# A change to a kernel

A Trainium2 kernel in Tile for eight cores. Each change is traced through the code before it is run; then its result is given, and at the end why.

## The inputs

From the reference program:

~~~python
kernel_name = 'mk_decoder_postln_d1_seqx_r4_2cbf70'
~~~

The reference program's inputs, by name, type and shape, before any split over the cores:

~~~text
x: bfloat16 [32, 256, 256]
ctx_1024: bfloat16 [32, 77, 256]
L0_attn_time_decay: bfloat16 [256]
L0_attn_time_first: bfloat16 [256]
L0_attn_time_mix_k: bfloat16 [1, 1, 256]
L0_attn_time_mix_v: bfloat16 [1, 1, 256]
L0_attn_time_mix_r: bfloat16 [1, 1, 256]
L0_attn_Wk: bfloat16 [256, 256]
L0_attn_Wv: bfloat16 [256, 256]
L0_attn_Wr: bfloat16 [256, 256]
L0_attn_Wo: bfloat16 [256, 256]
L0_xattn_Wq: bfloat16 [256, 256]
L0_xattn_Wk: bfloat16 [256, 256]
L0_xattn_Wv: bfloat16 [256, 256]
L0_xattn_Wo: bfloat16 [256, 256]
L0_xattn_q_norm_w: bfloat16 [16]
L0_xattn_k_norm_w: bfloat16 [16]
L0_ffn_w_gate: bfloat16 [1024, 256]
L0_ffn_w_up: bfloat16 [1024, 256]
L0_ffn_w_down: bfloat16 [256, 1024]
~~~

## The kernel

This version passes the check below. Parts that the changes do not touch are left out, as marked.

~~~python
from contextlib import ExitStack
import ml_dtypes
import numpy as np
import concourse.bass as bass
from concourse import mybir
DT = mybir.dt
AF = mybir.ActivationFunctionType
OP = mybir.AluOpType
AX = mybir.AxisListType
BF, F16, F32 = DT.bfloat16, DT.float16, DT.float32
CORE = ("core_a", "core_b", "hbm")
NB, T, C, S, H, D = 4, 256, 256, 77, 16, 16
NT = NB * T
INNER = 1024
MAGIC = 1536.0
NEG = -1.0e38
# ... lines 17 to 22 stand in the diff
    blk = np.zeros((128, 128), np.float32)
    hm = np.zeros((128, 8), np.float32)
    for o in range(128):
        blk[(o // 16) * 16:(o // 16) * 16 + 16, o] = 1.0 / D
        hm[o, o // 16] = 1.0
    onesblk = np.zeros((128, 5, 128), np.float32)
    neg = np.zeros((16, 2, 640), np.float32)
    hr = np.zeros((128, 5, 8), np.float32)
    for j in range(5):
        for p in range(JC[j]):
            h = (128 * j + p) // S
# ... lines 34 to 44 left out
    kc, ks = trig(S, 1000.0)
# ... lines 46 to 55 left out
class Plan:
    def __init__(self, engines):
        self.tasks, self.engines = [], engines
    def add(self, eng, ns, fn, deps=(), take=(), give=()):
        self.tasks.append((eng, ns, fn, tuple(deps), tuple(take), tuple(give)))
        return len(self.tasks) - 1
    def trace(self, order):
        for code in order or range(0, 4 * len(self.tasks), 4):
            eng, _, fn = self.tasks[code // 4][:3]
            if isinstance(eng, tuple):
                fn(self.engines[eng[code % 4]])
            else:
                fn()
ORDER = []
def kernel(tc, ins, outs):
    nc = tc.nc
    V, A, G, PE, SP = nc.vector, nc.scalar, nc.gpsimd, nc.tensor, nc.sync
    tabs = {}
    views = {}
    for nm, grp, dt_ in zip(("c1", "cf", "c2"), _tables(), (ml_dtypes.bfloat16, np.float32, ml_dtypes.bfloat16)):
        o = 0
        for k, a in grp.items():
            views[k] = (nm, o, a.shape[1])
            o += a.shape[1]
        tabs[nm] = (nc.inline_tensor(np.concatenate(list(grp.values()), 1).astype(dt_), name="tab_" + nm), o)
    with (
        nc.allow_low_precision(reason="bf16 intermediates"),
        tc.sbuf_pool(name="const", bufs=1) as cp,
        tc.sbuf_pool(name="work", bufs=2) as wp,
# ... lines 85 to 99 stand in the diff
            src = src[0, 0, :] if nm.startswith("time_mix") else src[:]
            (A if i in (0, 3) else G).dma_start(out=vrow[i][:], in_=src.rearrange("(a p) -> a p", p=128))
        idt = {}
        def diag(nm, val, dt_):
            t = cp.tile([128, 128], dt_, name=nm)
            G.memset(t[:], val)
            G.affine_select(t[:], t[:], [[1, 128]], OP.is_equal, 0.0, base=0, channel_multiplier=-1)
            idt[nm] = t
        load_vec(0, "time_mix_k")
        load_vec(3, "time_decay")
        A.preload_act_table_set("natural_log_exp_and_others")
# ... lines 111 to 118 left out
        for nm, dt_, np_ in (("c1", BF, 128), ("cf", F32, 128), ("c2", BF, 16)):
            t = cp.tile([np_, tabs[nm][1]], dt_, name="t_" + nm)
            tiles[nm] = t
        def K(name, a=0, n=None, p=128):
            if name in idt:
                return idt[name][0:p, a:128 if n is None else a + n]
            nm, b, w = views[name]
            return tiles[nm][0:p, b + a:b + a + (w if n is None else n)]
        xT = cp.tile([128, 2, NT], BF, name="xT")
        xf = ins["x"][:, :, :].rearrange("b t c -> (b t) c")
        def load_x(half):
            SP.dma_start_transpose(out=xT[:, :, 512 * half:512 * half + 512], in_=xf[512 * half:512 * half + 512, :])
# ... lines 131 to 140 left out
        for nm in ("cf", "c1"):
# ... lines 142 to 147 left out
        for nm in ("Wk", "Wv", "Wq", "Wo"):
# ... lines 149 to 189 left out
        add = plan.add
        here = {}
        for nm, ns in (("Wk", 3200), ("x0", 4400), ("Wv", 5200), ("Wr", 6300), ("x1", 7900), ("cf", 8300), ("c1", 9700),
                       ("cx", 10300), ("xWk", 10700), ("xWv", 11900), ("xWq", 13000), ("xWo", 14200), ("Wo", 15300), ("nw", 17500),
                       ("gate", 18800), ("up", 20900), ("down", 23000)):
            here[nm] = add("load " + nm, ns, lambda: None)
# ... lines 196 to 198 left out
        A.activation(wdec[:], vf[:, 3, :], AF.Exp)
        V.tensor_scalar(wdec[:], wdec[:], -1.0, None, OP.mult)
# ... lines 201 to 203 left out
        for i in range(4):
            G.memset(pbuf[i][:, :, 0:1], NEG)
            G.memset(aab[i][:, 0:1], 0.0)
            G.memset(bbb[i][:, 0:1], 0.0)
        yT = cp.tile([128, 2, 2, 512], BF, name="yT")
        mixw, mixed = {}, {}
        def copy(E, out, src):
            (A.copy if E is A else V.tensor_copy)(out, src)
        def shift_down(E, out, src):
            if E is A:
                A.activation(out, src, AF.Identity, bias=negm[:])
            else:
                V.tensor_scalar(out, src, -MAGIC, None, OP.add)
        def scaled(E, out, src, scale):
            if E is A:
                A.activation(out, src, AF.Identity, scale=scale)
            elif E is V:
                V.tensor_scalar(out, src, scale, None, OP.mult)
            else:
                G.tensor_scalar(out, src, scale, 1.0, OP.mult, OP.mult)
        def affine(E, out, src, scale, bias):
            if E is A:
                A.activation(out, src, AF.Identity, scale=scale, bias=bias)
            else:
                E.tensor_scalar(out, src, scale, bias, OP.mult, OP.add)
        def mix_weight(E, key, i, cb, part):
# ... lines 230 to 232 left out
            scaled(E, mixw[key][:, part, cb, :], src[:, cb, :], (om if part else vf)[:, i, cb:cb + 1])
        for i, key in ((0, "k"), (1, "v"), (2, "r")):
            mixed[key] = [add(("DVE", "ACT", "Pool"), (196, 320, 445), lambda E, k=key, i=i, cb=cb, part=part: mix_weight(E, k, i, cb, part),
                              [here["W" + key]]) for part in range(2) for cb in range(2)]
        def project(key, half, cb, ps):
            w_ = mixw[key]
            cs = slice(128 * cb, 128 * cb + 128)
            for kb in range(2):
                mm(ps, w_[:, 0, kb, cs], xT[:, kb, 512 * half:512 * half + 512], kb == 0, False)
            for kb in range(2):
                mm(b2(ps)[:, :, 1:256], w_[:, 1, kb, cs],
# ... lines 244 to 250 stand in the diff
            def sb(nm, dt_=BF):
                t[nm] = rp.tile([128, 512], dt_, name=nm, bufs=bufs(nm))
                return t[nm][:]
            def ps(nm, tag):
# ... lines 255 to 262 stand in the diff
                                     NEG, OP.add, OP.max)
            def peak():
# ... lines 265 to 270 stand in the diff
                mm(b2(t["k"]), K("nident"), P[:, :, 1:257], False, True)
# ... lines 272 to 290 stand in the diff
            ec = add("DVE", 202, lambda: V.tensor_scalar(t["er"][:], t["er"][:], 1e18, None, OP.min), [er])
            sp = add("ACT", 613, lambda: A.activation(sb("spl", F32), t["er"][:], AF.Ln, bias=epsln[:, 2:3]), [ec], take=["spl"], give=[(er, "er")])
            kv = add(("DVE", "Pool"), (335, 1107), lambda E: E.tensor_tensor(sb("kv"), t["e2b"][:], t["vt"][:], OP.mult), [x2, vt], take=["kv"], give=[(x2, "e2b"), (vt, "vt")])
            bs = add("DVE", 1116, lambda: V.tensor_tensor_scan(bb[:, 1:513], t["e1b"][:], t["e2b"][:], 0.0,
                                                               OP.mult, OP.add), [x1, x2], give=[(x1, "e1b"), (x2, "e2b")])
            as_ = add("DVE", 1116, lambda: V.tensor_tensor_scan(aa[:, 1:513], t["e1b"][:], t["kv"][:], 0.0,
                                                                OP.mult, OP.add), [x1, kv], give=[(x1, "e1b"), (kv, "kv")])
            ev = add(("Pool", "DVE"), (1107, 335), lambda E: E.tensor_tensor(sb("ev"), t["e2"][:], t["vt"][:], OP.mult), [e2, vt], take=["ev"], give=[(e2, "e2"), (vt, "vt")])
            de = add(("DVE", "Pool"), (335, 1107), lambda E: E.tensor_tensor(sb("den"), t["e1"][:], bb[:, 0:512], OP.mult), [e1, bs], take=["den"], give=[(e1, "e1")])
            def total():
                ps("dp", "c")
                mm(t["dp"][:], K("ident"), t["e2"][:], True, False)
                mm(t["dp"][:], K("ident"), t["den"][:], False, True)
            dp = add("PE", 525, total, [de, e2], take="c", give=[(e2, "e2"), (de, "den")])
            ld = add("ACT", 478, lambda: A.activation(sb("ld", F32), t["dp"][:], AF.Ln), [dp], give=[(dp, "c")], take=["ld"])
            ls = add(("Pool", "DVE"), (1217, 602), lambda E: E.tensor_tensor(t["ld"][:], t["ld"][:], t["spl"][:], OP.add), [ld, sp], give=[(sp, "spl")])
            rd = add("ACT", 520, lambda: A.activation(sb("rd"), t["ld"][:], AF.Exp, scale=-1.0), [ls], take=["rd"], give=[(ld, "ld")])
            n1 = add(("DVE", "Pool"), (335, 1107), lambda E: E.tensor_tensor(sb("num"), t["e1"][:], aa[:, 0:512], OP.mult), [e1, as_], take=["num"], give=[(e1, "e1")])
            n2 = add(("DVE", "Pool"), (335, 1107), lambda E: E.tensor_tensor(t["num"][:], t["num"][:], t["ev"][:], OP.add), [n1, ev], give=[(ev, "ev")])
            return add(("DVE", "Pool"), (335, 1107), lambda E: E.tensor_tensor(yT[:, half, cb, :], t["num"][:], t["rd"][:], OP.mult),
                       [n2, rd], give=[(n1, "num"), (rd, "rd")])
        def layer_norm(nm, t, lhs, wt, res, deps):
            def proj():
                ps = t["o"] = bank("d", (128, 2, 256))
                for i in range(2):
                    for kb in range(2):
                        mm(ps[:, i, :], lhs(kb, i), wt[:, kb, :], kb == 0, False)
                    for kb in range(2):
                        mm(ps[:, i, 128 * kb:128 * kb + 128], res(kb, i), K("ident"), False, kb == 1)
# ... lines 320 to 328 left out
            def power(E):
                t["r"] = wp.tile([128, 2], F32, name="rstd", bufs=8)
                if E is A:
                    lv = wp.tile([128, 2], F32, name="lnv", bufs=4)
                    A.activation(lv[:], t["var"][:], AF.Ln)
                    A.activation(t["r"][:], lv[:], AF.Exp, scale=-0.5)
                else:
                    G.tensor_tensor(t["r"][:], t["var"][:], mhalf[:, 0:2], OP.pow)
            def shift():
                t["nm"] = wp.tile([128, 2], F32, name="nmr", bufs=8)
                V.scalar_tensor_tensor(t["nm"][:], t["st"][:, :, 0], -1.0, t["r"][:], OP.mult, OP.mult)
# ... lines 340 to 343 left out
            pr = add("PE", 850, proj, deps, take="d")
            mo = add("DVE", 1130, moments, [pr])
            pw = add(*((("Pool", "ACT"), (664, 450)) if nm == "x1n" else (("Pool", "Pool"), (664, 664))), power, [mo])
# ... lines 347 to 349 left out
        def attn_out(b, ys):
            half, o, t = b // 2, 256 * (b % 2), {}
            xn = layer_norm("x1n", t, lambda kb, i: yT[:, half, kb, o + 128 * i:o + 128 * i + 128], wT["attn_Wo"],
                            lambda kb, i: xT[:, kb, 256 * b + 128 * i:256 * b + 128 * i + 128], ys + [here["Wo"]])
            def turn():
                t["t"] = bank("d", (128, 2, 256), BF)
                for cb in range(2):
                    for i in range(2):
                        PE.transpose(t["t"][:, cb, 128 * i:128 * i + 128], t["x"][:, i, 128 * cb:128 * cb + 128],
# ... lines 359 to 373 stand in the diff
            def power_sum():
                t["ss"] = bank("c")
                mm(t["ss"][:, 0:n], K("blk"), t["sq"][:, 0:n], True, True)
            def turned(k, nm, src):
# ... lines 378 to 393 stand in the diff
                       [sm, rq], give=[(r1, "r1"), (rq, "rq")])
        attT = yT
        qrs = [cp.tile([128, 2, 512], BF, name="qr%d" % i) for i in range(2)]
        def queries(half, xs):
            def mats(g):
                def f(k, ps):
                    w_ = (wT["xattn_Wq"], wP["Wq"])[k]
# ... lines 401 to 414 stand in the diff
                    V.tensor_reduce(mxs[:, i, 8 * g:8 * g + 8].rearrange("p (a h) -> p a h", a=2),
                                    ps[:, :, 0:4 * S].rearrange("p a (h s) -> p a h s", h=4), AX.X, OP.max)
            mps = bank("c", (16, 512), BF)
            for i in range(4):
                PE.transpose(mps[:, 128 * i:128 * i + 128], mxs[:, i, :], K("ident"))
            mxT = wp.tile([16, 512], BF, name="mxT")
            V.tensor_copy(mxT[:], mps[:])
            return mxT
        cxT = cp.tile([128, 2, NB, 3, S], BF, name="cxT")
        nws = cp.tile([128, 2, 2], F32, name="nws")
        qcw = cp.tile([128, 2, 256], BF, name="qcw")
        kcw = cp.tile([128, 2, S], BF, name="kcw")
        wP, partner, safe_v = {}, {}, []
        kblk = cp.tile([128, 2, NB, 8, S], BF, name="kblk")
        vx = cp.tile([128, 5, NB, 2, 8, 17], BF, name="vx")
        def tables():
            nps = bank("d", (128, 2, 2))
# ... lines 432 to 436 left out
        def bound():
            wmx = cp.tile([1, 2], F32, name="wmx")
            V.tensor_reduce(wmx[:], nrow[:], AX.X, OP.max, apply_absolute_value=True)
            V.tensor_tensor(wmx[:, 0:1], wmx[:, 0:1], wmx[:, 1:2], OP.mult)
            safe = cp.tile([1, 1], DT.int32, name="safe")
            V.tensor_scalar(safe[:], wmx[:, 0:1], SAFE, None, OP.is_le)
            safe_v.append(safe)
        tmp = {}
        ta = add("PE", 120, lambda: tmp.update(nps=tables()), [here["Wo"], here["nw"]], take="d")
        ta = add("DVE", 80, lambda: weigh_tables(tmp["nps"]), [ta], give=[(ta, "d")])
        weighed = {(nm, k): add(("DVE", "ACT", "Pool"), ns, lambda E, k=k, t=t, nm=nm, w=w: scaled(
            E, t[:, k, :], K(nm + "cs"[k]), nws[:, k, w:w + 1]), [ta])
            for nm, t, w, ns in (("q", qcw, 0, (196, 320, 445)), ("k", kcw, 1, (149, 200, 250))) for k in range(2)}
        bo = add("DVE", 500, bound, [here["nw"]])
        def partners(nm):
            t = cp.tile([128, 32, 2, 8], BF, name="wp_" + nm)
            s_ = wT["xattn_" + nm][:].rearrange("p a (h x e) -> p (a h) x e", x=2, e=8)
            for x_ in range(2):
                G.tensor_copy(t[:, :, x_, :], s_[:, :, 1 - x_, :])
            wP[nm] = t[:].rearrange("p (a h) x e -> p a (h x e)", a=2)
        for nm in ("Wk", "Wq"):
            partner[nm] = add("Pool", 680, lambda nm=nm: partners(nm), [here["x" + nm]])
        cxd = add("Pool", 130, lambda: G.tensor_copy(cx[:, :, 304:308], cx2[:, :, 12:16]), [here["xWk"]])
        cts = [add(("DVE", "Pool", "ACT"), (149, 340, 380), lambda E, cb=cb, r=r: (A.copy if E is A else E.tensor_copy)(
            cxT[:, cb, :, r, :], cx[:, cb, 0:308].rearrange("p (b s) -> p b s", b=NB)), [cxd])
            for cb in range(2) for r in range(3)]
        ready_k, ready_v = [], []
        def keys(g):
            def mats(k, ps):
                w_ = (wT["xattn_Wk"], wP["Wk"])[k]
                for kb in range(2):
                    mm(ps, w_[:, kb, 128 * g:128 * g + 128], cx[:, kb, 0:308], kb == 0, kb == 1)
            def kr():
                tmp["kr", g] = wp.tile([128, NB * S], BF, name="kr")
                return tmp["kr", g][:]
# ... lines 472 to 478 stand in the diff
        keys(1)
        def chunk_values(j, bp):
            nr, (h0, h1), o0 = JC[j], HC[j], (128 * j) % S
            ps = tmp["v", j, bp] = bank("d", (128, 2, 2, h1 - h0, 16))
            for b in range(2):
                for kb in range(2):
                    mm(ps[0:nr, b],
                       cxT[:, kb, 2 * bp + b, :, :].rearrange("p r s -> p (r s)")[:, o0:o0 + nr],
                       wT["xattn_Wv"][:, kb, :].rearrange("p (g h d) -> p g h d", g=2, h=8)[:, :, h0:h1, :],
                       kb == 0, kb == 1)
        def head_mask(j):
            h0, h1 = HC[j]
            return K("ones", 128 * j, 128, JC[j]).rearrange("p (o h c) -> p o h c", o=1, c=16)[:, :, h0:h1, :]
        def mask_values(j, bp):
            nr, (h0, h1) = JC[j], HC[j]
            V.tensor_tensor(vx[0:nr, j, 2 * bp:2 * bp + 2, :, h0:h1, 0:16].rearrange("p b g h d -> p (b g) h d"),
                            tmp["v", j, bp][0:nr].rearrange("p b g h d -> p (b g) h d"),
                            head_mask(j).to_broadcast([nr, 4, h1 - h0, 16]), OP.mult)
        def mask_ones(j):
            nr, (h0, h1) = JC[j], HC[j]
            G.tensor_copy(vx[0:nr, j, :, :, h0:h1, 16:17].rearrange("p b g h d -> p (b g) h d"),
                          head_mask(j)[:, :, :, 0:1].to_broadcast([nr, 8, h1 - h0, 1]))
        vz = add("Pool", 935, lambda: G.memset(vx[:, 0], 0.0), [here["c1"]])
        for j in range(5):
            for bp in range(2):
                p_ = add("PE", 240, lambda j=j, bp=bp: chunk_values(j, bp), cts + [here["xWv"]], take="d")
                ready_v.append(add("DVE", 250, lambda j=j, bp=bp: mask_values(j, bp), [p_, vz], give=[(p_, "d")]))
            ready_v.append(add("Pool", 165, lambda j=j: mask_ones(j), [vz]))
# ... lines 507 to 510 left out
        wg = cp.tile([128, 2, 1024], BF, name="wg")
        wu = cp.tile([128, 2, 1024], BF, name="wu")
        wd = cp.tile([128, 8, 256], BF, name="wd")
        tern = []
        def ternary(i, nm, dst):
            wm = wmean[:, i:i + 1]
            out = dst[:].rearrange("p a c -> p (a c)")
            def abs_sum(q):
                junk = rp.tile([128, 1024], BF, name="junk")
                A.activation(junk[:], flat[nm][:, 1024 * q:1024 * q + 1024], AF.Abs,
                             accum_out=asum[:, 2 * i + q:2 * i + q + 1])
            def mean():
                tmp["m", i] = bank("d", (128, 2))
                mm(tmp["m", i][:], part[:], asum[:, 2 * i:2 * i + 2], True, True)
            def inverse():
                V.tensor_reduce(wm, tmp["m", i][:], AX.X, OP.add)
                V.tensor_scalar(wm, wm, 1e-5, None, OP.max)
                V.reciprocal(winv[:, i:i + 1], wm)
            def snap(E, q):
                if q == 0:
                    tmp["t", i] = rp.tile([128, 2048], F16, name="tern", bufs=1)
                c = slice(1024 * q, 1024 * q + 1024)
                E.tensor_scalar(tmp["t", i][:, c], flat[nm][:, c], winv[:, i:i + 1], MAGIC, OP.mult, OP.add)
            def clip(q):
                c = slice(1024 * q, 1024 * q + 1024)
                V.tensor_scalar(tmp["t", i][:, c], tmp["t", i][:, c], MAGIC + 1.0, MAGIC - 1.0, OP.min, OP.max)
            def store_w(E, q):
                c = slice(1024 * q, 1024 * q + 1024)
                E.tensor_scalar(out[:, c], tmp["t", i][:, c], -MAGIC, 1.0, OP.add, OP.mult)
            sums = [add("ACT", 1090, lambda q=q: abs_sum(q), [here[nm]]) for q in range(2)]
            me = add("PE", 70, mean, sums, take="d")
            iv = add("DVE", 550, inverse, [me], give=[(me, "d")])
            s0 = add(("Pool", "DVE"), (1030, 400), lambda E: snap(E, 0), [iv], take=["tern"])
            sn = [s0, add(("Pool", "DVE"), (1030, 400), lambda E: snap(E, 1), [s0])]
            for q in range(2):
                cl = add("DVE", 335, lambda q=q: clip(q), [sn[q]])
                tern.append(add(("Pool", "DVE"), (1003, 340), lambda E, q=q: store_w(E, q), [cl], give=[(s0, "tern")]))
        part = cp.tile([128, 128], F32, name="part")
        G.memset(part[:], 1.0 / (INNER * C))
        for i, (nm, dst) in enumerate((("gate", wg), ("up", wu), ("down", wd))):
            ternary(i, nm, dst)
        ys = [unit(0, 0), unit(0, 1)]
        ys2 = [unit(1, 0), unit(1, 1)]
        x1s = [attn_out(0, ys), attn_out(1, ys)]
        qd = [queries(0, x1s)]
# ... lines 556 to 570 stand in the diff
                half, ts = b // 2, slice(256 * (b % 2), 256 * (b % 2) + 256)
                qr, o = qrs[half], 256 * (b % 2)
                mxT = None if fast else maxima[half]
                T_ = {}
                ready = qd[half] + ready_k if fast else []
                valued = ready_v if fast else []
                def chunk(ps, g, j):
                    nr = JC[j]
                    kf = kblk[:, g, b, :, :].rearrange("p h s -> p (h s)")
# ... lines 580 to 605 stand in the diff
                    for g in range(2):
                        for j in range(5):
                            nr = JC[j]
                            h0, h1 = HC[j] if j else (0, 8)
                            mm(av[:, 8 * g + h0:8 * g + h1, :], pt[0:nr, g, j, 128 * i:128 * i + 128],
                               vx[0:nr, j, b, g, h0:h1, :], j == 0, j == 4)
                def norm(i):
                    av = T_["av", i]
                    rden = wp.tile([128, 16, 1], F32, name="rden", bufs=8)
                    V.reciprocal(rden[:], av[:, :, 16:17])
                    at = wp.tile([128, 16, 16], BF, name="at", bufs=8)
                    V.tensor_tensor(at[:], av[:, :, 0:16], rden[:].to_broadcast([128, 16, 16]), OP.mult)
                    T_["at", i] = at[:].rearrange("p h d -> p (h d)")
                def flip():
                    T_["t"] = bank("c", (128, 2, 256), BF)
                    for i in range(2):
                        for g in range(2):
                            PE.transpose(T_["t"][:, g, 128 * i:128 * i + 128], T_["at", i][:, 128 * g:128 * g + 128],
                                         K("ident"))
                vs = [add("PE", 500, lambda i=i: value(i), es + valued, take="c", give=[(ss[0], "pt")]) for i in range(2)]
                ns = [add("DVE", 630, lambda i=i: norm(i), [vs[i]], give=[(vs[i], "c")]) for i in range(2)]
                fl = add("PE", 280, flip, ns, take="c")
                at = add(("ACT", "DVE"), (478, 335), lambda E: copy(E, attT[:, half, :, ts], T_["t"][:]), [fl], give=[(fl, "c")])
                xn = layer_norm("xn2", T_, lambda kb, i: attT[:, half, kb, o + 128 * i:o + 128 * i + 128],
                                wT["xattn_Wo"], lambda kb, i: x1T[:, half, kb, o + 128 * i:o + 128 * i + 128],
                                [at] + ([here["xWo"]] if fast else []))
                def maxabs():
                    am = T_["am"] = wp.tile([128, 2], F32, name="am", bufs=4)
                    V.tensor_reduce(am[:], T_["x"][:], AX.X, OP.max, apply_absolute_value=True)
                    V.tensor_scalar(am[:], am[:], 1e-5, 1.0 / 127.0, OP.max, OP.mult)
# ... lines 636 to 641 left out
                def scales():
# ... lines 643 to 645 left out
                    G.tensor_scalar(T_["gsc"][:], am[:], wmean[:, 0:1], 1.0, OP.mult, OP.mult)
                    G.tensor_scalar(T_["usc"][:], am[:], wmean[:, 1:2], 1.0, OP.mult, OP.mult)
                def turn_x():
                    ps = T_["xp"] = bank("d", (128, 2, 256), F16)
                    for cb in range(2):
                        for i in range(2):
                            PE.transpose(ps[:, cb, 128 * i:128 * i + 128], T_["xq"][:, i, 128 * cb:128 * cb + 128],
# ... lines 653 to 656 left out
                ma = add("DVE", 1010, maxabs, [xn])
                qu = add(("DVE", "ACT", "Pool"), (400, 800, 890), quant, [ma])
                sc = add("Pool", 480, scales, [ma])
                tx = add("PE", 280, turn_x, [qu], take="d")
                ub = add(("ACT", "DVE"), (571, 335), unbias_x, [tx], give=[(tx, "d")])
                fronts[b] = T_, ub, sc
                return es
            def tile(ti, gate):
                F_, ready, scaled = fronts[ti // 2]
# ... lines 666 to 672 stand in the diff
                               w_[:, kb, 512 * n:512 * n + 512], kb == 0, kb == 1)
                def silu():
                    T_["sg"] = late["lp"].tile([128, 1024], BF, name="sg", bufs=3)
                    A.activation(T_["sg"][:], T_["A"][:].rearrange("p a c -> p (a c)"), AF.Silu,
                                 scale=F_["gsc"][:, i:i + 1])
                def copy_up():
# ... lines 679 to 690 stand in the diff
                    V.reciprocal(ah[:, 2:3], ah[:, 1:2])
                def quant(E):
                    T_["hq"] = late["lp"].tile([128, 1024], F16, name="hq", bufs=3)
                    affine(E, T_["hq"][:], T_["hh"][:], T_["ah"][:, 2:3], magic(E))
# ... lines 695 to 706 stand in the diff
                def turn():
                    T_["hp"] = bank("c", (128, 1024), F16)
                    for q in range(8):
                        PE.transpose(T_["hp"][:, 128 * q:128 * q + 128], T_["hq"][:, 128 * q:128 * q + 128], id16[:])
                def unbias(E):
                    T_["hT"] = late["lp"].tile([128, 8, 128], BF, name="hT", bufs=3)
                    shift_down(E, T_["hT"][:].rearrange("p a t -> p (a t)"), T_["hp"][:])
                def down():
                    T_["dp"] = bank("d", (128, 256))
                    for q in range(8):
                        mm(T_["dp"][:], T_["hT"][:, q, :], wd[:, q, :], q == 0, q == 7)
                def residual():
                    T_["z"] = late["lp"].tile([128, 256], F32, name="z", bufs=4)
                    V.scalar_tensor_tensor(T_["z"][:], T_["dp"][:], T_["ah"][:, 3:4], F_["x"][:, i, :],
                                           OP.mult, OP.add)
                def moments():
                    T_["s6"] = late["lp"].tile([128, 6], F32, name="s63", bufs=8)
                    V.bn_stats(T_["s6"][:], T_["z"][:])
                def spread():
                    st = late["lp"].tile([128, 1, 2], F32, name="st3", bufs=8)
# ... lines 727 to 730 left out
                def power():
                    T_["r"] = late["lp"].tile([128, 1], F32, name="rstd1", bufs=8)
                    G.tensor_tensor(T_["r"][:], T_["var"][:], mhalf[:, 0:1], OP.pow)
                def shift(E):
                    T_["nm"] = late["lp"].tile([128, 1], F32, name="nmr1", bufs=8)
                    E.tensor_scalar(T_["nm"][:], T_["st"][:, :, 0], T_["r"][:], -1.0, OP.mult, OP.mult)
                def normalise(E):
                    affine(E, late["osb"][ti][:], T_["z"][:], T_["r"][:], T_["nm"][:])
                tu = add("PE", 540, turn, [qu], take="c", give=[(qu, "hq")])
                ut = add(("ACT", "DVE"), (998, 602), unbias, [tu], take=["hT"], give=[(tu, "c")])
                dn = add("PE", 1060, down, [ut], take="d", give=[(ut, "hT")])
# ... lines 742 to 744 left out
                pw = add("Pool", 505, power, [sp])
                sh = add(("Pool", "DVE"), (255, 130), shift, [pw])
                no = add(("Pool", "ACT"), (527, 480), normalise, [sh], give=[(rz, "z")])
                def send():
                    sem = late["cc"].sems[ti if fast else 0]
                    total[0] += late["cc"].remote_dma_broadcast_einops(late["every"][ti][:], late["osb"][ti][:], remote_sem=sem,
                                                               repeat="R p f -> S p R f")
                    if fast:
                        late["cc"].wait_inc(sem, total[0], acquire=[late["every"][ti][:]])
                        total[0] = 0
# ... lines 755 to 764 stand in the diff
                for b in range(NB):
                    batch(b)
                    tile(2 * b, gate)
                    tile(2 * b + 1, gate)
            return total
        def store(ti):
            SP.dma_start(out=ov[:, :, ti, :], in_=late["every"][ti][:])
        with ExitStack() as scope:
            scope.enter_context(tc.manual_schedule())
            tasks(plan, scope, True)
            plan.trace(ORDER)
        safe = nc.values_load(safe_v[0][:], min_val=0, max_val=1)
        with tc.If(safe < 1):
            maxima = [row_max(0, qrs[0]), row_max(1, qrs[1])]
            with tc.collective(replica_groups=[list(range(8))], shared_outs=[e[:] for e in late["every"]], sems=1) as cc:
                late["cc"] = cc
                plan = Plan(engines)
                add = plan.add
                total = tasks(plan, maxima, False)
                plan.trace(None)
                cc.wait_inc(cc.sems[0], total[0], acquire=[e[:] for e in late["every"]])
                for ti in range(8):
                    store(ti)
~~~

## The check

Each version is built for the chip and then run in the instruction-level simulator with its race detector on. The run must end, and the outputs must be finite and agree with the reference within bounds. A version can fail by a data race, a semaphore race, a deadlock, NaN or inf, wrong values, a read of memory that it has not written, or a refusal by the build. The simulator fills memory that was never written with NaN and refuses most reads of bytes that still belong to an earlier tile. Tile gives a tile its slot at its first write; tiles of one tag take their slots in the order in which the code first writes them, while other ready work may be reordered; a deadlock over slots is found when the kernel is built.

## Change 1, to the kernel above

~~~diff
--- before.py
+++ after.py
@@ -17,6 +17,7 @@
 JC = [128, 128, 128, 128, 104]
 HC = [(128 * j // 77, (128 * j + JC[j] - 1) // 77 + 1) for j in range(5)]
 SAFE = 10.0
+FOLDED = (1, 2, 3, 4, 5)
 def input_shard_spec():
     return {"x": (CORE, None, None), "ctx_1024": (CORE, None, None)}
 def _tables():
@@ -85,15 +86,17 @@
         tc.psum_pool(name="ps", bufs=1) as pp,
         ExitStack() as stack,
     ):
-        raw_scope = ExitStack()
+        raw_scope, late = ExitStack(), {}
         rp = raw_scope.enter_context(tc.sbuf_pool(name="raw", bufs=1))
+        pa = raw_scope.enter_context(tc.psum_pool(name="ps_a", bufs=1))
         def mm(out, lhsT, rhs, start, stop):
             return PE.matmul(out, lhsT, rhs, start=start, stop=stop, skip_group_check=True)
         def bank(tag, shape=None, dt=F32):
-            big = tag in "AB"
-            if shape is None:
-                shape = (128, 2, 512) if big else (128, 512)
-            return pp.tile(list(shape), dt, tag=tag, bufs=1 if big else 2, name="ps" + tag)
+            if tag == "A":
+                pool, n = (late["pa"], 2) if late else (pa, 4)
+            else:
+                pool, n = pp, 2
+            return pool.tile(list(shape or (128, 512)), dt, tag=tag, bufs=n, name="ps" + tag)
         vrow = [cp.tile([2, 128], BF, name="vrow%d" % i) for i in range(5)]
         def load_vec(i, nm):
             src = ins["L0_attn_" + nm]
@@ -244,7 +247,6 @@
                    b2(xT[:, kb, 512 * half:512 * half + 512])[:, :, 0:255], False, kb == 1)
         def unit(half, cb):
             u, w, i = vf[:, 4, cb:cb + 1], wdec[:, cb:cb + 1], half * 2 + cb
-            ring = "AB"[cb]
             P, aa, bb = pbuf[i], aab[i], bbb[i]
             x_ = here["x%d" % half]
             t = {}
@@ -255,8 +257,7 @@
                 t[nm] = bank(tag)
                 return t[nm][:]
             def pk():
-                ka = ps("ka", ring)
-                t["k"], t["a"] = ka[:, 0, :], ka[:, 1, :]
+                t["k"] = bank("A")[:]
                 project("k", half, cb, t["k"])
             def scan(b):
                 V.tensor_tensor_scan(P[:, b, 1:257], w.to_broadcast([128, 256]), t["k"][:, 256 * b:256 * b + 256],
@@ -265,6 +266,7 @@
                 t["M"] = rp.tile([128, 2, 256], BF, name="M", bufs=2)
                 V.scalar_tensor_tensor(t["M"][:], b2(t["k"]), u, P[:, :, 0:256], OP.add, OP.max)
             def a_step():
+                t["a"] = bank("A")[:]
                 mm(b2(t["a"]), K("ident"), P[:, :, 0:256], True, False)
                 mm(b2(t["a"]), K("nident"), P[:, :, 1:257], False, True)
             def k_step():
@@ -272,19 +274,19 @@
             def less(which):
                 mm(b2(t[which]), K("ident"), P[:, :, 1:257], False, False)
                 mm(b2(t[which]), K("nident"), t["M"][:], False, True)
-            kp = add("PE", 1060, pk, mixed["k"] + [x_], take=ring)
+            kp = add("PE", 1060, pk, mixed["k"] + [x_], take="A")
             vp = add("PE", 1060, lambda: project("v", half, cb, ps("v", "c")), mixed["v"] + [x_], take="c")
             vt = add(("ACT", "DVE"), (478, 602), lambda E: copy(E, sb("vt"), t["v"][:]), [vp], give=[(vp, "c")], take=["vt"])
             sc = [add("DVE", 582, lambda b=b: scan(b), [kp]) for b in range(2)]
             pm = add("DVE", 663, peak, sc, take=["M"])
-            a1 = add("PE", 525, a_step, sc + [here["c1"]])
+            a1 = add("PE", 525, a_step, sc + [here["c1"]], take="A")
             x1 = add("ACT", 571, lambda: A.activation(sb("e1b", F32), t["a"], AF.Exp, bias=w), [a1], take=["e1b"])
             k1 = add("PE", 262, k_step, [pm])
             x2 = add("ACT", 478, lambda: A.activation(sb("e2b"), t["k"], AF.Exp), [k1], take=["e2b"])
             a2 = add("PE", 525, lambda: less("a"), [x1, pm], give=[(pm, "M")])
-            e1 = add("ACT", 478, lambda: A.activation(sb("e1"), t["a"], AF.Exp), [a2], give=[(kp, ring)], take=["e1"])
+            e1 = add("ACT", 478, lambda: A.activation(sb("e1"), t["a"], AF.Exp), [a2], give=[(a1, "A")], take=["e1"])
             k2 = add("PE", 525, lambda: less("k"), [x2], give=[(pm, "M")])
-            e2 = add("ACT", 571, lambda: A.activation(sb("e2"), t["k"], AF.Exp, bias=u), [k2], give=[(kp, ring)], take=["e2"])
+            e2 = add("ACT", 571, lambda: A.activation(sb("e2"), t["k"], AF.Exp, bias=u), [k2], give=[(kp, "A")], take=["e2"])
             pr = add("PE", 1060, lambda: project("r", half, cb, ps("r", "c")), mixed["r"] + [x_], take="c")
             er = add("ACT", 478, lambda: A.activation(sb("er"), t["r"][:], AF.Exp, scale=-1.0), [pr],
                      give=[(pr, "c")], take=["er"])
@@ -359,15 +361,13 @@
                                      K("ident"))
             tu = add("PE", 280, turn, [xn], take="d")
             return add(("ACT", "DVE"), (478, 335), lambda E: copy(E, x1T[:, half, :, o:o + 256], t["t"][:]), [tu], give=[(tu, "d")])
-        def rope(ring, mats, n, tab, nb, per, out, deps, tabbed):
+        def rope(mats, n, tab, nb, per, out, deps, tabbed):
             t = {}
             def v3(ap):
                 return ap.rearrange("p (b t) -> p b t", b=nb)
             def proj(k):
-                if k == 0:
-                    t["qp"] = bank(ring)
-                    t["q"], t["p"] = t["qp"][:, 0, :], t["qp"][:, 1, :]
-                mats(k, t["qp"][:, k, 0:n])
+                t["qp"[k]] = bank("A")[:]
+                mats(k, t["qp"[k]][:, 0:n])
             def sb(nm, dt_=BF):
                 t[nm] = wp.tile([128, 512], dt_, name=nm, bufs=2)
                 return t[nm][:, 0:n]
@@ -378,16 +378,16 @@
                 V.tensor_tensor(v3(sb(nm)), v3(t[src][:, 0:n]), tab(k).to_broadcast([128, nb, per]), OP.mult)
             d_ = 60 + n * 1.04
             a_ = 150 + n * 0.72
-            p0 = add("PE", n * 1.05, lambda: proj(0), deps, take=ring)
-            p1 = add("PE", n * 1.05, lambda: proj(1), deps + [p0])
-            sq = add("ACT", a_, lambda: A.activation(sb("sq"), t["q"][:, 0:n], AF.Square), [p0], give=[(p0, ring)], take=["sq"])
+            p0 = add("PE", n * 1.05, lambda: proj(0), deps, take="A")
+            p1 = add("PE", n * 1.05, lambda: proj(1), deps, take="A")
+            sq = add("ACT", a_, lambda: A.activation(sb("sq"), t["q"][:, 0:n], AF.Square), [p0], give=[(p0, "A")], take=["sq"])
             ps = add("PE", n * 0.52, power_sum, [sq, here["c1"]], take="c", give=[(sq, "sq")])
             lq = add("ACT", a_ + 50, lambda: A.activation(sb("lq", F32), t["ss"][:, 0:n], AF.Ln, bias=epsln[:, 1:2]), [ps],
                      give=[(ps, "c")], take=["lq"])
             rq = add("ACT", a_, lambda: A.activation(sb("rq"), t["lq"][:, 0:n], AF.Exp, scale=-0.5), [lq],
                      take=["rq"], give=[(lq, "lq")])
-            r1 = add("DVE", d_, lambda: turned(0, "r1", "q"), [p0, weighed[tabbed, 0]], give=[(p0, ring)], take=["r1"])
-            r2 = add("DVE", d_, lambda: turned(1, "r2", "p"), [p1, weighed[tabbed, 1]], give=[(p0, ring)], take=["r2"])
+            r1 = add("DVE", d_, lambda: turned(0, "r1", "q"), [sq, weighed[tabbed, 0]], give=[(p0, "A")], take=["r1"])
+            r2 = add("DVE", d_, lambda: turned(1, "r2", "p"), [p1, weighed[tabbed, 1]], give=[(p1, "A")], take=["r2"])
             sm = add(("Pool", "DVE"), (2.1 * n + 30, 65 + n * 0.53), lambda E: E.tensor_tensor(t["r1"][:, 0:n], t["r1"][:, 0:n], t["r2"][:, 0:n],
                                                                    OP.add), [r1, r2], give=[(r2, "r2")])
             return add(("DVE", "Pool"), (65 + n * 0.53, 2.1 * n + 30), lambda E: E.tensor_tensor(out(), t["r1"][:, 0:n], t["rq"][:, 0:n], OP.mult),
@@ -401,14 +401,14 @@
                     for kb in range(2):
                         mm(ps, w_[:, kb, 128 * g:128 * g + 128], x1T[:, half, kb, :], kb == 0, kb == 1)
                 return f
-            return [rope("AB"[g], mats(g), 512, lambda k: qcw[:, k:k + 1, :], 2, 256, lambda g=g: qrs[half][:, g, :],
+            return [rope(mats(g), 512, lambda k: qcw[:, k:k + 1, :], 2, 256, lambda g=g: qrs[half][:, g, :],
                          xs + [partner["Wq"], here["xWq"]], "q") for g in range(2)]
         def row_max(half, qr):
             mxs = wp.tile([128, 4, 16], BF, name="mxs")
             for i in range(4):
                 b = half * 2 + i // 2
                 for g in range(2):
-                    ps = bank("AB"[g])
+                    ps = bank("A", (128, 2, 512))
                     for q in range(2):
                         mm(ps[:, q, 0:4 * S], qr[:, g, 128 * i:128 * i + 128],
                            kblk[:, g, b, 4 * q:4 * q + 4, :], True, True)
@@ -472,7 +472,7 @@
             def spread(eng, h):
                 eng.tensor_scalar(kblk[:, g, :, h, :], tmp["kr", g][:, :].rearrange("p (b s) -> p b s", b=NB),
                                   K("hm", h, 1), 1.0, OP.mult, OP.mult)
-            done = rope("AB"[g], mats, NB * S, lambda k: kcw[:, k:k + 1, :], NB, S, kr, [partner["Wk"], cxd], "k")
+            done = rope(mats, NB * S, lambda k: kcw[:, k:k + 1, :], NB, S, kr, [partner["Wk"], cxd], "k")
             for h in range(8):
                 ready_k.append(add(("DVE", "Pool"), (209, 489), lambda E, h=h: spread(E, h), [done, here["cf"]]))
         keys(0)
@@ -556,15 +556,14 @@
         x1s = [attn_out(2, ys2), attn_out(3, ys2)]
         qd.append(queries(1, x1s))
         ov = outs[0][:, :, :].rearrange("(r b) (h p) c -> p r (b h) c", r=8, p=128)
-        late = {}
         def go_late(scope):
             raw_scope.close()
+            late["pa"] = stack.enter_context(tc.psum_pool(name="late_ps", bufs=1, reuse_waits="tile"))
             late["lp"] = stack.enter_context(tc.sbuf_pool(name="late", bufs=2, reuse_waits="tile"))
             late["every"] = [late["lp"].tile([128, 8, 256], BF, name="every%d" % k, bufs=1) for k in range(8)]
             late["osb"] = [late["lp"].tile([128, 256], BF, name="osb%d" % k, bufs=1) for k in range(8)]
             late["cc"] = scope.enter_context(
                 tc.collective(replica_groups=[list(range(8))], shared_outs=[e[:] for e in late["every"]], sems=8))
-            A.preload_act_table_set("silu_and_others")
         def tasks(plan, maxima, fast):
             fronts = {}
             def batch(b):
@@ -580,26 +579,29 @@
                     mm(ps, kf[:, 128 * j:128 * j + nr], qr[:, g, ts], True, mxT is None)
                     if mxT is not None:
                         mm(ps, K("neg", 640 * g + 128 * j, nr, 16), mxT[:, ts], False, True)
-                def score(g):
-                    if g == 0:
+                def score(g, p):
+                    if g == 0 and p == 0:
                         T_["pt"] = wp.tile([128, 2, 5, 256], BF, name="pt", bufs=4)
-                    T_[g] = bank("AB"[g], (128, 4, 256))
-                    for j in range(4):
-                        chunk(T_[g][:, j, :], g, j)
+                    T_[g, p] = bank("A", (128, 2, 256))
+                    for j in range(2):
+                        chunk(T_[g, p][:, j, :], g, 2 * p + j)
                 def score_rest():
                     T_[2] = bank("c", (128, 2, 256))
                     for g in range(2):
                         chunk(T_[2][0:104, g, :], g, 4)
-                def exp(g):
-                    if g < 2:
-                        e = A.activation(T_["pt"][:, g, 0:4, :], T_[g][:], AF.Exp)
-                    else:
-                        e = A.activation(T_["pt"][0:104, :, 4, :], T_[2][0:104], AF.Exp)
-                ss = [add("PE", 560, lambda: score(0), ready, take=("A", "pt"))]
-                ss += [add("PE", 560, lambda: score(1), ss, take="B"),
-                       add("PE", 280, score_rest, ss, take="c")]
-                es = [add("ACT", (904, 904, 478)[g], lambda g=g: exp(g), [ss[g]], give=[(ss[g], "ABc"[g])])
-                      for g in range(3)]
+                def exp(g, p):
+                    A.activation(T_["pt"][:, g, 2 * p:2 * p + 2, :], T_[g, p][:], AF.Exp)
+                def exp_rest():
+                    A.activation(T_["pt"][0:104, :, 4, :], T_[2][0:104], AF.Exp)
+                ss, es = [], []
+                for g in range(2):
+                    for p in range(2):
+                        first = g == 0 and p == 0
+                        ss.append(add("PE", 255, lambda g=g, p=p: score(g, p), ready + ss[:1],
+                                      take=("A", "pt") if first else "A"))
+                        es.append(add("ACT", 478, lambda g=g, p=p: exp(g, p), [ss[-1]], give=[(ss[-1], "A")]))
+                ss.append(add("PE", 255, score_rest, ready + ss[:1], take="c"))
+                es.append(add("ACT", 478, exp_rest, [ss[-1]], give=[(ss[-1], "c")]))
                 def value(i):
                     pt = T_["pt"]
                     av = T_["av", i] = bank("c", (128, 16, 17))
@@ -666,7 +668,7 @@
                 i = ti % 2
                 T_ = {}
                 def expand(tag, w_):
-                    T_[tag] = bank(tag)
+                    T_[tag] = bank("A", (128, 2, 512))
                     for n in range(2):
                         for kb in range(2):
                             mm(T_[tag][:, n, :], F_["xqT"][:, kb, 128 * i:128 * i + 128],
@@ -679,12 +681,18 @@
                     T_["ub"] = late["lp"].tile([128, 1024], BF, name="ub", bufs=3)
                     A.activation(T_["ub"][:], T_["B"][:].rearrange("p a c -> p (a c)"), AF.Identity,
                                  scale=F_["usc"][:, i:i + 1])
-                def glu():
-                    T_["hh"] = late["lp"].tile([128, 1024], BF, name="hh", bufs=4)
-                    V.tensor_tensor(T_["hh"][:], T_["sg"][:], T_["ub"][:], OP.mult)
+                def glu(E, h):
+                    if h == 0:
+                        T_["hh"] = late["lp"].tile([128, 1024], BF, name="hh", bufs=4)
+                    c = slice(512 * h, 512 * h + 512)
+                    E.tensor_tensor(T_["hh"][:, c], T_["sg"][:, c], T_["ub"][:, c], OP.mult)
+                def fold():
+                    T_["fo"] = late["lp"].tile([128, 512], BF, name="fo", bufs=3)
+                    G.tensor_tensor(T_["fo"][:], T_["hh"][:, 0:512], T_["hh"][:, 512:1024], OP.abs_max)
                 def maxabs():
                     ah = T_["ah"] = late["lp"].tile([128, 4], F32, name="ah", bufs=8)
-                    V.tensor_reduce(ah[:, 0:1], T_["hh"][:], AX.X, OP.max, apply_absolute_value=True)
+                    V.tensor_reduce(ah[:, 0:1], (T_["fo"] if folded else T_["hh"])[:], AX.X, OP.max,
+                                    apply_absolute_value=True)
                 def step_size():
                     ah = T_["ah"]
                     V.tensor_scalar(ah[:, 1:2], ah[:, 0:1], 1.0 / 127.0, 1e-5 / 127.0, OP.mult, OP.max)
@@ -695,12 +703,18 @@
                 def out_scale():
                     ah = T_["ah"]
                     G.tensor_scalar(ah[:, 3:4], ah[:, 1:2], wmean[:, 2:3], 1.0, OP.mult, OP.mult)
-                gp = add("PE", 1060, lambda: expand("A", wg), [ready], take="A")
-                up = add("PE", 1060, lambda: expand("B", wu), [ready], take="B")
-                si = add("ACT", 998, silu, [gp, scaled] + gate, take=["sg"], give=[(gp, "A")])
-                cu = add("ACT", 998, copy_up, [up, scaled] + gate, take=["ub"], give=[(up, "B")])
-                hh = add("DVE", 602, glu, [si, cu], take=["hh"], give=[(si, "sg"), (cu, "ub")])
-                ma = add("DVE", 1135, maxabs, [hh])
+                gp = add("PE", 1060, lambda: expand("A", wg), [ready] + opened, take="F")
+                up = add("PE", 1060, lambda: expand("B", wu), [ready] + opened, take="F")
+                si = add("ACT", 998, silu, [gp, scaled] + gate, take=["sg"], give=[(gp, "F")])
+                cu = add("ACT", 998, copy_up, [up, scaled] + gate, take=["ub"], give=[(up, "F")])
+                hh = add(("DVE", "Pool"), (335, 1107), lambda E: glu(E, 0), [si, cu], take=["hh"], give=[(si, "sg"), (cu, "ub")])
+                h1 = add(("DVE", "Pool"), (335, 1107), lambda E: glu(E, 1), [hh], give=[(si, "sg"), (cu, "ub")])
+                folded = ti in FOLDED
+                if folded:
+                    fo = add("Pool", 1107, fold, [h1], take=["fo"])
+                    ma = add("DVE", 602, maxabs, [fo], give=[(fo, "fo")])
+                else:
+                    ma = add("DVE", 1135, maxabs, [h1])
                 ss = add("DVE", 280, step_size, [ma])
                 qu = add(("DVE", "ACT", "Pool"), (400, 1000, 1090), quant, [ss], take=["hq"], give=[(hh, "hh")])
                 oc = add("Pool", 240, out_scale, [ss])
@@ -755,10 +769,11 @@
                         store(ti)
                 add("Pool", 100, send, [no])
             total = [0]
-            gate = []
+            opened, gate = [], []
             if fast:
                 es = [e for b in range(NB) for e in batch(b)]
-                gate = [add("ACT", 1283, lambda: go_late(maxima), es + tern + ys + ys2)]
+                opened = [add("open", 0, lambda: go_late(maxima), es + tern + ys + ys2)]
+                gate = [add("ACT", 1283, lambda: A.preload_act_table_set("silu_and_others"), opened)]
                 for ti in range(8):
                     tile(ti, gate)
             else:
~~~

### Trace

1. Hunks in the diff's order.
- `FOLDED` is a new module constant naming tiles 1 to 5.
- `late` is created beside `raw_scope`. A PSUM pool `pa` opens inside `raw_scope`. `bank` sends tag "A" to `pa` (4 slots), or to `late["pa"]` (2 slots) once `late` is non-empty. Every other tag goes to `pp` with 2 slots.
- `unit`: `t["k"]` and `t["a"]` become two "A" tiles instead of halves of one ring tile.
- `rope`: `t["q"]` and `t["p"]` become two "A" tiles, the `ring` argument is dropped, and `r1` depends on `sq`.
- `queries`, `row_max` and `keys`: call changes. `row_max` takes a (128, 2, 512) "A" tile.
- `go_late`: opens `late_ps`. The table preload moves to its own task.
- `batch`: scores are split into (g, p) pairs of one bank each, plus a rest tile.
- `tile`: `expand` uses tag "A" with (128, 2, 512). `glu` runs in halves. `fold` and its tag "fo" are new.
- `tasks`: `opened` is a task with engine "open", separate from `gate`.

2. PSUM space. `pp` holds c and d at 2 slots each. The widest visible shapes are (128, 512) F32, (128, 2, 256) F32 and (128, 1024) F16, each 2048 bytes, so 4 banks. `pa` holds four slots of 512 F32, 4 banks. The total is 8, which is what a partition has. Late, (128, 2, 512) F32 is 4096 bytes, two banks, and two slots make 4 banks. `raw_scope.close()` runs before `late["pa"] = stack.enter_context(...)`, so both 4-bank pools are never open together. The total stays at 8.

3. Does any visible caller still pass "B" or a ring? `rope` takes `mats` first, and both callers now do so. `expand("B", wu)` uses "B" only as a dictionary key, since the line is `T_[tag] = bank("A", (128, 2, 512))`. `row_max` and `score` name "A". Calls to `bank` inside left-out lines cannot be seen, and the verdict does not rest on them.

4. Which pool is chosen, and when? `ORDER = []`, so `trace` walks `range(0, 4 * len(self.tasks), 4)`: program order, engine index 0. Units, ropes and the four batches are added before `opened`. Their `bank("A")` calls run while `late` is `{}` and reach `pa`. The open task then fills `late["pa"]` first. Tiles 0 to 7 follow and reach the late pool. Could a closed `pa` be written? Only tasks after the open one could do it, and those are `tile` (late) and the slow path (late). The removed `late = {}` further down no longer rebinds the name, so `bank` sees the same dictionary.

5. Does `trace` accept the engine "open"? `isinstance(eng, tuple)` is false for a string, so `fn()` is called. `take="F"` and `give` are only stored, and `trace` reads just the first three fields. The tag F is never turned into a tile.

6. Slots of "A" in the first unit. `pk` first writes slot 0 and `a_step` slot 1. `e1` is the last reader of `a`, `e2` of `k`. Unit (0,1) takes slots 2 and 3, unit (1,0) comes back to slots 0 and 1, and all earlier readers precede it in program order. In `rope`, `proj(0)` and `proj(1)` take two slots; the last readers `r1` and `r2` are traced before the next rope starts. Batch 0 takes (0,0), (0,1), (1,0), (1,1), four slots, each exp traced directly after its score. Batch 3 does the same. In a late tile, gate and up fill both slots, then `silu` and `copy_up` read them; tile 1's gate waits for tile 0's `silu`, which comes earlier. No slot wait points forward.

7. Accumulation bits. `a_step` writes `b2(t["a"])` with start True over all 512 columns, then with False. `less("a")` later adds with False, and the bits are still set, because no other start touches that bank. For `k`, `project` begins with `kb == 0`, and later matmuls add. Placing `a` in its own bank means its start cannot clear the bits of `k`; the Trainium skill's PSUM page puts the cleared region at one 2 KiB bank per quadrant. In `score`, chunk j=1 starts in the bank where j=0 is complete. That clears bits and not data, and nothing adds to j=0 afterwards. With `mxT` set, each chunk's second matmul comes directly after its first, before the next start. This holds too.

8. Score indices. p=0 covers chunks 0 and 1, p=1 covers `2 * p + j` = 2 and 3, and each has nr = 128. `exp` writes `pt[:, g, 2p:2p+2, :]` from a (128, 2, 256) tile. `exp_rest` writes partitions 0 to 103 of chunk 4, and `value` reads `pt[0:nr, ...]` with nr = 104 there. Every byte read has been written. `pt` is created at g=0, p=0, before any exp. `vs` depends on all five of `es`.

9. `rope` reads: `sq` on ACT and `r1` on DVE both read bank q. The PSUM page warns that even reads of two engines collide. Tile serialises two engines within a bank, and `r1` now lists `sq`. `t["q"][:, 0:n]` slices an access pattern of 512 columns, with n = 512 or 308.

10. `glu`: h=0 creates `hh` and writes columns 0:512; h=1 writes 512:1024. `fold` reads both halves after `h1` and writes all 512 columns of `fo`. `maxabs` reduces `fo` if `folded`. `folded` is local to each `tile` call and set before the closures run, so tile 0 reads `hh` and tile 3 reads `fo`. The maximum over |a| and |b| pairs equals the maximum over 1024 elements, with no rounding, since bf16 values are selected. Pool sees only SBUF operands in `fold`. The Trainium skill does not say whether Pool takes `OP.abs_max`; Pool already runs `OP.pow` through the same call.

11. SBUF growth: `fo` is 3 slots of 1 KiB in the late pool. The total cannot be formed from the printed lines, and the growth is small.

12. Does the activation table still precede the first Silu? The preload task is added after `opened` and before any `tile`. ACT is strict FIFO, and the last Exp of the batches is traced earlier. The order on ACT is as before.

13. Late PSUM over old `pa` banks: the first gate tile covers two banks last used by score tiles whose readers are the exps. The pool asks for `reuse_waits="tile"`, the argument that the passing late SBUF pool uses, so its first write waits on those tiles. Whether `psum_pool` takes the keyword is not shown, which leaves a small doubt.

14. The slow path: `row_max` writes `ps[:, q, 0:4 * S]`, 308 columns in each bank of a two-bank tile, then reads both. Scores of (128, 2, 256) fit a two-bank slot. `opened` is `[]` there.

15. Weighing: no fault was found. The riskiest new access is the late two-bank "A" tile over the closed `pa` banks, closed by the per-tile waits of the late pool and by program order. The remaining doubts are builder acceptance of `abs_max` on Pool and of the pool keyword. The forecast is a pass.

Verdict before the run: it passes the check (chance of passing: 85 in 100).

### Result

The version was refused by the build.

~~~text
AssertionError: tensor_tensor on nc.gpsimd: abs_max with in0 dt.bfloat16, in1 dt.bfloat16 and out dt.bfloat16 has no Pool-engine datapath: with a floating-point out the Pool engine runs only pow, or add, subtract and mult on floating-point inputs (neuron-cc: NCC_IBIR766 "the Pool engine only supports pow/add/subtract/mult for float TensorTensor", or NCC_IXCG966 / NCC_IXCG083 when in0 is a 32- or 64-bit integer); use nc.vector.tensor_tensor
~~~

## Trying a fix

The message refuses a `tensor_tensor` on `nc.gpsimd` with `abs_max`, both inputs and the output bfloat16. The line is `G.tensor_tensor(T_["fo"][:], ...)` in `fold`, which the change added. `folded` is false for tile 0 and true from tile 1 on, so tile 1 traces it first. Step 10 left this open and leaned on `OP.pow`, but the message allows Pool only pow, add, subtract and mult here; one admitted operator does not speak for another. A repair can take the pairwise maximum of magnitudes on another engine, if one has it. The message names `nc.vector.tensor_tensor`, which keeps the fold, its tag and `FOLDED`. The other printed Pool tensor-tensor calls use add, mult or pow. The task's engine and cost entries are brought into line.

~~~diff
--- before.py
+++ after.py
@@ -689,5 +689,5 @@
                 def fold():
                     T_["fo"] = late["lp"].tile([128, 512], BF, name="fo", bufs=3)
-                    G.tensor_tensor(T_["fo"][:], T_["hh"][:, 0:512], T_["hh"][:, 512:1024], OP.abs_max)
+                    V.tensor_tensor(T_["fo"][:], T_["hh"][:, 0:512], T_["hh"][:, 512:1024], OP.abs_max)
                 def maxabs():
                     ah = T_["ah"] = late["lp"].tile([128, 4], F32, name="ah", bufs=8)
@@ -712,5 +712,5 @@
                 folded = ti in FOLDED
                 if folded:
-                    fo = add("Pool", 1107, fold, [h1], take=["fo"])
+                    fo = add("DVE", 335, fold, [h1], take=["fo"])
                     ma = add("DVE", 602, maxabs, [fo], give=[(fo, "fo")])
                 else:
~~~

The refused operator no longer reaches Pool, and both halves of `hh` are written before the fold reads them. No tile, slot or byte is added. The build reached `fold` only after `go_late` had run, so the keyword of the late PSUM pool was accepted. What remains is whether the Vector operator takes magnitudes of both inputs, and any fault in the new PSUM slots that the refusal hid. Both look unlikely. Chance of passing: 87 in 100.

The patched version stopped with an error in the simulator.

~~~text
concourse.bass_interp.WorkerFailure: Worker process crashed during simulation: 1 (exit code 1), 2 (exit code 1), 3 (exit code 1), 4 (exit code 1), 5 (exit code 1), 6 (exit code 1), 7 (exit code 1), 8 (exit code 1)
Worker 1 raised NotImplementedError: DVE TensorTensor wait:S[DVE_88]>=240 out=[dt.bfloat16@fo_1409_set:[[512, 128], [1, 512]]] in=[dt.bfloat16@hh_1406_set:[[1024, 128], [1, 512]], dt.bfloat16@hh_1406_set+512:[[1024, 128], [1, 512]]] op=AluOpType.abs_max  update:S[DVE_88]++1 layer=timed_kernel: abs_max has no VectorE implementation on trn2 (neuron-cc rejects it); use GpSimd
(The other workers' errors are in this exception's `raised`, and on stderr.)
~~~

### A second try, on top of the first

The first fault is gone, for the build ran through, but the first patch fell short: it followed the build message's advice to `nc.vector`, and the Vector engine lacks the operator too. Worker 1 names the DVE TensorTensor with output `fo_1409` and the two 512-column halves of `hh_1406`: `fold`. All eight workers crashed; only this one's error is printed. Its advice to use GpSimd meets the earlier refusal, which leaves Pool no `abs_max` for these bfloat16 operands. So `abs_max` itself must go. With a and b the halves, max(|a|, |b|) is max(a, -a, -b, b), three `scalar_tensor_tensor` steps with mult and max, the second and third accumulating in `fo`. A plain max of a and b would lose large negative values, which the later absolute reduce could not restore. No other printed line names `abs_max`.

~~~diff
--- before.py
+++ after.py
@@ -689,5 +689,8 @@
                 def fold():
                     T_["fo"] = late["lp"].tile([128, 512], BF, name="fo", bufs=3)
-                    V.tensor_tensor(T_["fo"][:], T_["hh"][:, 0:512], T_["hh"][:, 512:1024], OP.abs_max)
+                    lo, hi, fo_ = T_["hh"][:, 0:512], T_["hh"][:, 512:1024], T_["fo"][:]
+                    V.scalar_tensor_tensor(fo_, lo, -1.0, lo, OP.mult, OP.max)
+                    V.scalar_tensor_tensor(fo_, hi, -1.0, fo_, OP.mult, OP.max)
+                    V.scalar_tensor_tensor(fo_, hi, 1.0, fo_, OP.mult, OP.max)
                 def maxabs():
                     ah = T_["ah"] = late["lp"].tile([128, 4], F32, name="ah", bufs=8)
@@ -712,5 +715,5 @@
                 folded = ti in FOLDED
                 if folded:
-                    fo = add("DVE", 335, fold, [h1], take=["fo"])
+                    fo = add("DVE", 1806, fold, [h1], take=["fo"])
                     ma = add("DVE", 602, maxabs, [fo], give=[(fo, "fo")])
                 else:
~~~

The kernel already uses `scalar_tensor_tensor` on this engine with mult and with max. Multiplying by 1 or -1 and selecting a maximum rounds nothing, so `fo` holds exact bfloat16 magnitudes. The in-place steps read and write the same addresses, and Tile orders them. No space is added. The simulator stopped at this operator, so a later race or a wrong value could still show; the trace of the PSUM slots makes that unlikely. Chance of passing: 86 in 100.

The patched version passed the check.

The run confirms that the kernel passes once `abs_max` is gone and `fo` is built from mult and max; it was not run on a chip. The patch cures the fault for the check and keeps the fold. It gives up the fold's place on Pool: three Vector instructions over 512 columns now stand before the reduce. That the `fo` task's cost of 1806 fits was not tested. No other printed place needs mending. The first try's "true from tile 1 on" was too wide: `FOLDED` names tiles 1 to 5, so `folded` is false again for tiles 6 and 7, and tile 1 is still the first to trace `fold`.

## Why change 1 failed

Legality goes by engine, operation and dtype together, and the two messages give it for this operation: a bf16 pairwise `abs_max` is refused on Pool by the build and has no Vector implementation on trn2. Their advice sends each case to the other engine, so moving the instruction cannot mend it. Before the change the magnitudes were taken inside `V.tensor_reduce` with `apply_absolute_value=True`, and no pairwise `abs_max` was needed.

On a chip. The build refuses this version, so no program exists and nothing reaches a chip.

The trace in hindsight. Step 10 went wrong. It reached the right line and then leaned on "Pool already runs `OP.pow` through the same call", as if one accepted operation vouched for another. The printed Pool `tensor_tensor` calls show only add, mult and pow, so `abs_max` was the one operation there with no precedent, and it was new. Step 15 then wrote that no fault was found, which was false; it kept `abs_max` as a remaining doubt and ranked the two-bank "A" tile above it.

The other doubt, `reuse_waits="tile"` on the late PSUM pool in steps 13 and 15, proved harmless: the patched version keeps it and passes. So do the slots and accumulation bits of steps 2, 4, 6, 7 and 8, on which the patch changed nothing.

The first try made a similar slip. It took the build message's advice as proof that the Vector engine has the operation, though no printed line used it there. The patched version uses only operations that the kernel already ran on that engine.

To carry over. When a change puts a new operation on an engine, check that exact operation and its dtypes against what the engine runs; another operation accepted through the same call proves nothing, and neither does a message's advice to use another engine. Where no engine has it, build it from operations that the kernel already uses: max(|a|, |b|) is the maximum of a, -a, b and -b.
